# A change to a kernel

A Trainium2 kernel in Tile for eight cores. Each change is traced through the code before it is run; then its result is given, and at the end why.

## The inputs

From the reference program:

~~~python
kernel_name = 'mk_adj_resnorm_d1_adj_r2_4501f5'
~~~

The reference program's inputs, by name, type and shape, before any split over the cores:

~~~text
x: bfloat16 [8192, 128]
adj: bfloat16 [8192, 8192]
L0_gnn_Wq: bfloat16 [128, 128]
L0_gnn_bq: bfloat16 [128]
L0_gnn_Wk: bfloat16 [128, 128]
L0_gnn_bk: bfloat16 [128]
L0_gnn_Wv: bfloat16 [128, 128]
L0_gnn_bv: bfloat16 [128]
L0_gnn_Ws: bfloat16 [128, 128]
L0_gnn_bs: bfloat16 [128]
L0_gnn_Wb: bfloat16 [384, 1]
~~~

## The kernel

This version passes the check below. Lines that stand in the diff are not repeated here, as marked.

~~~python
import math
import concourse.bass as bass
import concourse.tile as tile
from concourse import mybir
BF = mybir.dt.bfloat16
F32 = mybir.dt.float32
I32 = mybir.dt.int32
ALU = mybir.AluOpType
ACT = mybir.ActivationFunctionType
AX = mybir.AxisListType
N, D, H, C = 8192, 128, 4, 32
R = N // 8
# ... lines 13 to 30 stand in the diff
    nc = tc.nc
    out = outs[0]
    pid = nc.partition_id()
    x, adj = ins["x"], ins["adj"]
    x_own = x[:, :].rearrange("(r c) f -> c r f", c=8)[bass.ds(pid, 1)]
    adj_own = adj[:, :].rearrange("(r c) m -> c r m", c=8)[bass.ds(pid, 1)]
    PS = bass.MemoryType.PSUM
    with tc.tile_pool(name="const", bufs=1) as cp:
        W = {}
        xoT = cp.tile([128, 1, R], BF, name="xoT")
        K = cp.tile([128, 64, 128], BF, name="K")
        xT = K[:].rearrange("p (o b) f -> p o (b f)", o=1)
        nc.sync.dma_start_transpose(out=xT[:, :, 0:1024], in_=x[0:1024, :])
        nc.sync.dma_start_transpose(out=xoT[:], in_=x_own[0])
        for i in range(1, 8):
            nc.sync.dma_start_transpose(out=xT[:, :, i * 1024 : (i + 1) * 1024], in_=x[i * 1024 : (i + 1) * 1024, :])
        for k in ("Wk", "Wv", "Wq", "Ws"):
            W[k] = cp.tile([128, 128], BF, name=k)
            (nc.gpsimd if k == "Ws" else nc.scalar).dma_start(out=W[k][:], in_=ins["L0_gnn_" + k][:, :])
        bq = cp.tile([128, 1], BF, name="bq")
        nc.scalar.dma_start(out=bq[:], in_=ins["L0_gnn_bq"][:].rearrange("(p o) -> p o", o=1))
        onesr = cp.tile([1, 128], BF, name="onesr")
        nc.vector.memset(onesr[:], 1.0)
        onesm = cp.tile([128, 128], BF, name="onesm")
        nc.vector.memset(onesm[:], 1.0)
        iot = cp.tile([128, 128], F32, name="iot")
        nc.gpsimd.iota(iot[:], pattern=[[1, 128]], base=0, channel_multiplier=-1, allow_small_or_imprecise_dtypes=True)
        ident = cp.tile([128, 128], F32, name="ident")
# ... lines 59 to 70 stand in the diff
        nc.gpsimd.dma_start(out=bs[:], in_=ins["L0_gnn_bs"][:].rearrange("(o p) -> o p", o=1))
        wb = cp.tile([128, 3, 128], BF, name="wb")
        nc.gpsimd.dma_start(
            out=wb[:], in_=ins["L0_gnn_Wb"][:, :].rearrange("(a f) o -> o a f", a=3).broadcast_to([128, 3, 128])
        )
        xo = cp.tile([128, 8, 128], BF, name="xo")
        nc.gpsimd.dma_start(out=xo[:], in_=x_own[0].rearrange("(t p) f -> p t f", p=128))
        w13 = cp.tile([128, 1, 128], F32, name="w13")
# ... lines 79 to 95 stand in the diff
            sl = slice(ts[0], ts[-1] + 1, ts[1] - ts[0])
            den = fs.tile([128, nt, H], F32, name="den")
# ... lines 98 to 111 stand in the diff
            nz = fs.tile([128, nt, H], F32, name="nz")
            e2.tensor_scalar(out=nz[:], in0=dz[:], scalar1=-1.0, scalar2=1.0, op0=ALU.mult, op1=ALU.add)
            of = o[:].rearrange("p t c h -> p t (c h)")
            t1 = fs.tile([128, nt, 128], F32, name="t1")
            t2 = fs.tile([128, nt, 128], F32, name="t2")
            for t in range(nt):
                e2.tensor_tensor(
                    out=t1[:, t, :].rearrange("p (c h) -> p c h", h=H),
                    in0=bvb[:].rearrange("p (h c) -> p c h", h=H),
                    in1=nz[:, t : t + 1, :].broadcast_to([128, C, H]),
                    op=ALU.mult,
                )
            e2.tensor_tensor(out=of, in0=of, in1=t1[:], op=ALU.add)
            e2.tensor_tensor(out=t1[:], in0=of, in1=w13[:].broadcast_to([128, nt, 128]), op=ALU.mult)
            e2.tensor_tensor(out=t2[:], in0=xr[:, sl, :], in1=w23[:].broadcast_to([128, nt, 128]), op=ALU.mult)
            e2.tensor_tensor(out=t1[:], in0=t1[:], in1=t2[:], op=ALU.add)
            lg = fs.tile([128, nt], F32, name="lg")
            nc.vector.reduce_sum(out=lg[:], in_=t1[:], axis=AX.X)
# ... lines 130 to 162 stand in the diff
                nc.tensor.matmul(p[:, 0 : c1 - c0], lhsT=W["Wq"][:], rhs=xoT[:, 0, c0:c1], start=True, stop=True)
                nc.vector.tensor_scalar(out=qT[:, c0:c1], in0=p[:, 0 : c1 - c0], scalar1=bq[:], scalar2=None, op0=ALU.add)
                for h in range(H):
                    eng = nc.vector if c0 == 0 else nc.gpsimd
                    eng.tensor_copy(out=Q[32 * h : 32 * h + 32, h, c0:c1], in_=qT[32 * h : 32 * h + 32, c0:c1])
            def project(i):
                p = kb.tile([128, 512], F32, name="k")
                nc.tensor.matmul(p[:], lhsT=W["Wk"][:], rhs=xT[:, 0, i * 512 : (i + 1) * 512], start=True, stop=True)
                nc.scalar.copy(out=kT[:, i * 512 : (i + 1) * 512], in_=p[:])
                p2 = vb.tile([128, 4, 128], F32, name="v")
                for j in range(4):
                    b = 4 * i + j
# ... lines 175 to 327 stand in the diff
                        seq.append(k)
            def get_at(key):
                if key not in at_of:
                    at_of[key] = load(*key)
                return at_of[key]
# ... lines 333 to 340 stand in the diff
            def stage_prep(w, ahead):
                want = max(seq.index(k) for k in keys(min(w, nW - 1))) + ahead
# ... lines 343 to 430 stand in the diff
                    nat = mb.tile([128, 2, 2, 128], F32, name="m")
                    for t in range(2):
                        for a in range(2):
# ... lines 434 to 440 stand in the diff
                    p = mb.tile([128, 512], F32, name="m")
                    nc.tensor.matmul(p[:], lhsT=W["Wk"][:], rhs=xoT[:, 0, i * 512 : (i + 1) * 512], start=True, stop=True)
                    nc.vector.tensor_reduce(out=mx[:, i : i + 1], in_=p[:], axis=AX.X, op=ALU.max, apply_absolute_value=True)
# ... lines 444 to 467 stand in the diff
                stage_prep(w, 1)
# ... lines 469 to 474 stand in the diff
                    need_blocks(w + GL + 10)
                    stage_gather(w + GL)
                if w < nW:
                    stage_scores(w)
                if w >= LAG:
                    stage_av(w - LAG)
                if w == 2:
                    for i in range(2):
                        p = mb.tile([128, 4, 128], F32, name="m")
                        for j in range(4):
                            t = 4 * i + j
                            nc.tensor.matmul(p[:, j, :], lhsT=onesr[:], rhs=bs[:], start=True, stop=False)
                            nc.tensor.matmul(
                                p[:, j, :], lhsT=xoT[:, 0, t * 128 : (t + 1) * 128], rhs=W["Ws"][:], start=False, stop=True
                            )
# ... lines 490 to 507 stand in the diff
            st4 = gd.tile([128, 8], F32, name="st4")
            nc.vector.memset(st4[:], 0.0)
            thr = gd.tile([1, 8], F32, name="thr")
            nc.vector.memset(thr[:], SAFE / SCALE)
            nc.vector.memset(thr[:, 4:5], 0.5)
            mall = gd.tile([128, 3], F32, name="mall")
            nc.vector.tensor_reduce(
                out=mall[:], in_=everyT[:, :, 256:259].rearrange("p r c -> p c r"), axis=AX.X, op=ALU.max
            )
            for h in range(H):
                nc.vector.tensor_tensor(
                    out=st4[32 * h : 32 * h + 32, h : h + 1], in0=mall[32 * h : 32 * h + 32, 1:2],
                    in1=mall[32 * h : 32 * h + 32, 2:3], op=ALU.mult,
                )
            nc.vector.tensor_copy(out=st4[:, 4:5], in_=mall[:, 0:1])
            bp = gps.tile([1, 8], F32, name="bp")
            nc.tensor.matmul(bp[:], lhsT=onesf[:], rhs=st4[:], start=True, stop=True)
            good = gd.tile([1, 8], F32, name="good")
            nc.vector.tensor_tensor(out=good[:], in0=bp[:], in1=thr[:], op=ALU.is_le)
            goodi = gd.tile([1, 1], I32, name="goodi")
            with nc.allow_low_precision(reason="0 or 1"):
# ... lines 529 to 540 stand in the diff
    PS = bass.MemoryType.PSUM
    with tc.tile_pool(name="fb", bufs=1) as fb, tc.tile_pool(name="fbp", bufs=2, space=PS) as fp:
        nat = fb.tile([128, 8, 2, 128], F32, name="natf")
        with tc.For_i(0, 8, 1) as i:
            row = i * 128
            an = fb.tile([128, N], BF, name="an")
            nc.sync.dma_start(out=an[:], in_=adj_own[0][bass.ds(row, 128), :])
            neg = fb.tile([128, N], BF, name="neg")
            nc.vector.tensor_scalar(out=neg[:], in0=an[:], scalar1=0.0, scalar2=-1e30, op0=ALU.is_equal, op1=ALU.mult)
            nc.vector.tensor_scalar(out=an[:], in0=an[:], scalar1=0.0, scalar2=None, op0=ALU.not_equal)
            qt = fb.tile([128, 128], BF, name="qt")
            nc.vector.tensor_copy(out=qt[:], in_=qT[:, bass.ds(row, 128)])
            for h in range(H):
                sm = fb.tile([128, N], F32, name="sm")
                for j in range(N // 512):
                    s = fp.tile([128, 512], F32, name="sf")
                    nc.tensor.matmul(
                        s[:], lhsT=qt[32 * h : 32 * h + 32, :], rhs=kT[32 * h : 32 * h + 32, j * 512 : (j + 1) * 512],
                        start=True, stop=True, tile_position=(32 * h, 0),
                    )
                    nc.vector.tensor_tensor(
                        out=sm[:, j * 512 : (j + 1) * 512], in0=s[:], in1=neg[:, j * 512 : (j + 1) * 512], op=ALU.add
                    )
                mx = fb.tile([128, 1], F32, name="mx")
                nc.vector.tensor_reduce(out=mx[:], in_=sm[:], axis=AX.X, op=ALU.max)
                nc.vector.tensor_scalar(out=sm[:], in0=sm[:], scalar1=mx[:], scalar2=None, op0=ALU.subtract)
                nc.scalar.activation(out=sm[:], in_=sm[:], func=ACT.Exp, scale=SCALE)
                nc.vector.tensor_tensor(out=sm[:], in0=sm[:], in1=an[:], op=ALU.mult)
                acc = fp.tile([128, 32], F32, name="af")
                for b in range(64):
                    tp = fp.tile([128, 128], F32, name="tp")
                    nc.tensor.transpose(out=tp[:], in_=sm[:, b * 128 : (b + 1) * 128], identity=ident[:])
# ... lines 573 to 585 stand in the diff
~~~

## The check

Each version is built for the chip and then run in the instruction-level simulator with its race detector on. The run must end, and the outputs must be finite and agree with the reference within bounds. A version can fail by a data race, a semaphore race, a deadlock, NaN or inf, wrong values, a read of memory that it has not written, or a refusal by the build. The simulator fills memory that was never written with NaN and refuses most reads of bytes that still belong to an earlier tile. Tile gives a tile its slot at its first write; tiles of one tag take their slots in the order in which the code first writes them, while other ready work may be reordered; a deadlock over slots is found when the kernel is built.

## Change 1, to the kernel above

~~~diff
--- before.py
+++ after.py
@@ -13,18 +13,14 @@
 RT = 64
 SCALE = 1.0 / math.sqrt(C)
 SAFE = 75.0
-A, B, L = (64, 2), (32, 1), (64, 4)
-ROWS = [
-    ["D"] * 8,
-    ["D"] * 3 + [A] * 3 + [B] * 2,
-    ["D", "D+", A] + [B] * 5,
-    ["D", A] + [B] * 6,
-    ["D", A] + [B] * 6,
-    ["D+", A] + [B] * 6,
-    ["D+"] + [B] * 7,
-    ["D+"] + [B] * 7,
+A, L = (64, 2), (64, 4)
+SLOTS = 64
+PASSES = [
+    [("D", 8, 4)] * 3 + [("H", 8, A)] * 5,
+    [("D", 8, 4), ("D", 4, A)] + [("C", 0, A)] * 4 + [("C", 0, L)] * 2,
+    [("D", 8, 4)] + [("C", 0, A)] * 2 + [("C", 0, L)] * 5,
+    [("D", 4, A), ("C", 0, A)] + [("C", 0, L)] * 6,
 ]
-PASSES = [(0, 7), (1, 6), (2, 5), (3, 4)]
 def input_shard_spec():
     return {}
 def kernel(tc, ins, outs):
@@ -59,12 +55,17 @@
         nc.vector.tensor_scalar(out=ident[:], in0=iot[:], scalar1=0.0, scalar2=None, op0=ALU.is_equal)
         tri = cp.tile([128, 128], BF, name="tri")
         nc.vector.tensor_scalar(out=tri[:], in0=iot[:], scalar1=0.0, scalar2=None, op0=ALU.is_ge)
-        slots = cp.tile([128, 64, 16], BF, name="slots")
-        nc.gpsimd.iota(slots[:], pattern=[[1, 64], [0, 16]], base=1, channel_multiplier=0, allow_small_or_imprecise_dtypes=True)
+        slots = cp.tile([128, 64, 32], BF, name="slots")
+        nc.gpsimd.iota(slots[:], pattern=[[1, 64], [0, 32]], base=1, channel_multiplier=0, allow_small_or_imprecise_dtypes=True)
         kT = cp.tile([128, N], BF, name="kT")
         qT = cp.tile([128, R], BF, name="qT")
         Q = cp.tile([128, H, R], BF, name="Q")
-        nc.gpsimd.memset(Q[:], 0.0)
+        nc.vector.memset(Q[:], 0.0)
+        V = cp.tile([128, 64, H, 64], BF, name="V")
+        nc.gpsimd.memset(V[:, :, :, 32:64], 1.0)
+        VS = [cp.tile([128, 4, H, 64], BF, name=f"VS{i}") for i in range(5)]
+        for v in VS:
+            nc.gpsimd.memset(v[:, :, :, 32:64], 1.0)
         bvb = cp.tile([128, 128], BF, name="bvb")
         nc.gpsimd.dma_start(out=bvb[:], in_=ins["L0_gnn_bv"][:].rearrange("(o p) -> o p", o=1).broadcast_to([128, 128]))
         bs = cp.tile([1, 128], BF, name="bs")
@@ -79,17 +80,11 @@
         nc.gpsimd.tensor_tensor(out=w13[:, 0, :], in0=wb[:, 0, :], in1=wb[:, 2, :], op=ALU.add)
         w23 = cp.tile([128, 1, 128], F32, name="w23")
         nc.gpsimd.tensor_tensor(out=w23[:, 0, :], in0=wb[:, 1, :], in1=wb[:, 2, :], op=ALU.subtract)
-        fin = cp.tile([128, 8, 128], BF, name="fin")
         mhalf = cp.tile([128, 8], F32, name="mhalf")
         nc.gpsimd.memset(mhalf[:], -0.5)
-        V = cp.tile([128, 64, 128], BF, name="V")
         xr = cp.tile([128, 8, 128], F32, name="xr")
-        y = cp.tile([128, 8, 128], F32, name="y")
-        mv = cp.tile([128, 8, nc.vector.BN_AGGR_DIM], F32, name="mv")
         vals = cp.tile([128, 1024], BF, name="vals")
-        lim = cp.tile([128, 1024], BF, name="lim")
         nc.gpsimd.memset(vals[:], 0.0)
-        nc.gpsimd.memset(lim[:], 0.0)
         vcol = [0]
         def epilogue(nat, ts, fs, e2, where):
             nt = len(ts)
@@ -98,14 +93,15 @@
             dz = fs.tile([128, nt, H], F32, name="dz")
             rec = fs.tile([128, nt, H], F32, name="rec")
             o = fs.tile([128, nt, C, H], F32, name="o")
-            d = nat[:, :, 1, :].rearrange("p t (h c) -> p t h c", h=H)[:, :, :, 0]
+            nat = nat.rearrange("p t a f -> p t (a f)").rearrange("p t (h c) -> p t h c", h=H)
+            d = nat[:, :, :, 32]
             nc.vector.tensor_scalar(out=dz[:], in0=d, scalar1=0.0, scalar2=None, op0=ALU.is_equal)
             nc.vector.tensor_tensor(out=den[:], in0=d, in1=dz[:], op=ALU.add)
             nc.vector.reciprocal(out=rec[:], in_=den[:])
             for t in range(nt):
                 nc.vector.tensor_tensor(
                     out=o[:, t].rearrange("p c h -> p h c"),
-                    in0=nat[:, t, 0, :].rearrange("p (h c) -> p h c", h=H),
+                    in0=nat[:, t, :, 0:32],
                     in1=rec[:, t, :].rearrange("p (h o) -> p h o", o=1).broadcast_to([128, H, C]),
                     op=ALU.mult,
                 )
@@ -130,33 +126,35 @@
             beta = fs.tile([128, nt, 1], F32, name="beta")
             nc.scalar.activation(out=beta[:, :, 0], in_=lg[:], func=ACT.Tanh, scale=0.5)
             e2.tensor_scalar(out=beta[:], in0=beta[:], scalar1=0.5, scalar2=0.5, op0=ALU.mult, op1=ALU.add)
+            y = fs.tile([128, nt, 128], F32, name="y")
             e2.tensor_tensor(out=t2[:], in0=xr[:, sl, :], in1=of, op=ALU.subtract)
             e2.tensor_tensor(out=t2[:], in0=t2[:], in1=beta[:].broadcast_to([128, nt, 128]), op=ALU.mult)
             e2.tensor_tensor(out=t2[:], in0=t2[:], in1=of, op=ALU.add)
-            e2.tensor_tensor(out=y[:, sl, :], in0=t2[:], in1=xo[:, sl, :], op=ALU.add)
+            e2.tensor_tensor(out=y[:], in0=t2[:], in1=xo[:, sl, :], op=ALU.add)
+            mv = fs.tile([128, nt, nc.vector.BN_AGGR_DIM], F32, name="mv")
             st = fs.tile([128, nt, nc.vector.BN_STATS_DIM], F32, name="st")
             rs = fs.tile([128, nt], F32, name="rs")
             for i, t in enumerate(ts):
-                nc.vector.bn_stats(out=st[:, i, :], in_=y[:, t, :])
-                nc.vector.bn_aggr(out=mv[:, t, :], in_=st[:, i, :])
-            nc.vector.tensor_scalar(out=rs[:], in0=mv[:, sl, 1], scalar1=1e-5, scalar2=None, op0=ALU.add)
+                nc.vector.bn_stats(out=st[:, i, :], in_=y[:, i, :])
+                nc.vector.bn_aggr(out=mv[:, i, :], in_=st[:, i, :])
+            nc.vector.tensor_scalar(out=rs[:], in0=mv[:, :, 1], scalar1=1e-5, scalar2=None, op0=ALU.add)
             nc.gpsimd.tensor_tensor(out=rs[:], in0=rs[:], in1=mhalf[:, 0:nt], op=ALU.pow)
             for i, t in enumerate(ts):
                 nc.vector.tensor_scalar(
-                    out=where(t), in0=y[:, t, :], scalar1=mv[:, t, 0:1], scalar2=rs[:, i : i + 1],
+                    out=where(t), in0=y[:, i, :], scalar1=mv[:, i, 0:1], scalar2=rs[:, i : i + 1],
                     op0=ALU.subtract, op1=ALU.mult,
                 )
         with tc.tile_pool(name="sp", bufs=2, space=PS) as sp, tc.tile_pool(name="kb", bufs=1, space=PS) as kb, tc.tile_pool(
             name="vb", bufs=1, space=PS
         ) as vb, tc.tile_pool(name="mb", bufs=1, space=PS) as mb, tc.tile_pool(name="ap", bufs=1, space=PS) as ap, tc.tile_pool(
-            name="adjp", bufs=16
-        ) as jp, tc.tile_pool(name="ep", bufs=4) as ep, tc.tile_pool(name="gp", bufs=2) as gpool, tc.tile_pool(
+            name="adjp", bufs=5
+        ) as jp, tc.tile_pool(name="ep", bufs=6) as ep, tc.tile_pool(name="gp", bufs=2) as gpool, tc.tile_pool(
             name="fs", bufs=1
         ) as fs:
             warm = mb.tile([128, 512], F32, name="m")
             for i in range(14):
                 nc.tensor.matmul(
-                    warm[:], lhsT=onesm[:], rhs=slots[:, 0:32, :], start=True, stop=True
+                    warm[:], lhsT=onesm[:], rhs=slots[:, 0:16, :], start=True, stop=True
                 )
             for c0, c1 in ((0, 128), (128, 512), (512, 1024)):
                 p = mb.tile([128, 512], F32, name="m")
@@ -175,153 +173,154 @@
                     nc.tensor.matmul(
                         p2[:, j, :], lhsT=xT[:, 0, b * 128 : (b + 1) * 128], rhs=W["Wv"][:], start=True, stop=True
                     )
-                nc.vector.tensor_copy(out=V[:, 4 * i : 4 * i + 4, :], in_=p2[:])
+                nc.vector.tensor_copy(
+                    out=V[:, 4 * i : 4 * i + 4, :, 0:32], in_=p2[:].rearrange("p b (h c) -> p b h c", h=H)
+                )
                 if i % 4 == 3:
                     g = i // 4
                     nc.sync.dma_start_transpose(
                         out=K[:, 16 * g : 16 * g + 16, :], in_=kT[:, g * 2048 : (g + 1) * 2048]
                     )
-            def load(t, gi):
-                at = jp.tile([128, 8, 128], BF, name="at")
+            def load(q, gi):
+                at = jp.tile([128, 8, 256], BF, name="at")
                 nc.sync.dma_start_transpose(
-                    out=at[:], in_=adj_own[0][t * 128 : (t + 1) * 128, gi * 1024 : (gi + 1) * 1024]
+                    out=at[:], in_=adj_own[0][q * 256 : (q + 1) * 256, gi * 1024 : (gi + 1) * 1024]
                 )
                 return at
-            def dense_mask(at, nb):
-                mk = jp.tile([128, 8, 128], BF, name="mk", bufs=6)
-                nc.vector.tensor_scalar(out=mk[:, 0:nb, :], in0=at[:, 0:nb, :], scalar1=0.0, scalar2=None, op0=ALU.not_equal)
-                return mk
-            def col4(out, lhsT, rhs, start, stop):
-                for q in range(4):
+            def dense_mask(at, nb, nr):
+                mk = jp.tile([128, 8, 256], BF, name="mk", bufs=3)
+                v = mk[:].rearrange("p b r -> p (b r)")[:, 0 : nb * nr].rearrange("p (b r) -> p b r", b=nb)
+                nc.vector.tensor_scalar(out=v, in0=at[:, 0:nb, 0:nr], scalar1=0.0, scalar2=None, op0=ALU.not_equal)
+                return v
+            def col2(out, lhsT, rhs, start, stop):
+                for i in range(2):
                     nc.tensor.matmul(
-                        out(q), lhsT=lhsT(q), rhs=rhs(q), start=start, stop=stop, tile_position=(0, 32 * q)
-                    )
-            def prep(at, b0, nb, cls):
-                Cs, Ww = cls
-                T = nb * 2
-                fi = gpool.tile([128, 16], I32, name="fi")
+                        out(i), lhsT=lhsT(i), rhs=rhs(i), start=start, stop=stop, tile_position=(0, 64 * i)
+                    )
+            def prep(at, b0, nb, k0, nk, Ww):
+                T = nb * nk
+                fi = gpool.tile([128, 32], I32, name="fi")
                 nc.vector.tensor_reduce(
-                    out=fi[:, 0:T].rearrange("p (b k) -> p b k", k=2),
-                    in_=at[:, b0 : b0 + nb, :].bitcast(I32).rearrange("p b (k w) -> p b k w", k=2),
+                    out=fi[:, 0:T].rearrange("p (b k) -> p b k", k=nk),
+                    in_=at[:, b0 : b0 + nb, k0 * RT : (k0 + nk) * RT].bitcast(I32).rearrange("p b (k w) -> p b k w", k=nk),
                     axis=AX.X, op=ALU.max, apply_absolute_value=True,
                 )
-                f = gpool.tile([128, 16], BF, name="f")
+                f = gpool.tile([128, 32], BF, name="f")
                 nc.vector.tensor_scalar(out=f[:, 0:T], in0=fi[:, 0:T], scalar1=0, scalar2=None, op0=ALU.not_equal)
                 ps = mb.tile([128, 512], F32, name="m")
-                fw = f[:, 0:T].rearrange("p (w j k) -> p w j k", j=Ww, k=2)
-                col4(
-                    lambda q: ps[32 * q : 32 * q + 32, 0:T], lambda q: tri[:, 32 * q : 32 * q + 32],
-                    lambda q: f[:, 0:T], True, Ww == 1,
+                fw = f[:, 0:T].rearrange("p (w j k) -> p w j k", j=Ww, k=nk)
+                col2(
+                    lambda i: ps[64 * i : 64 * i + 64, 0:T], lambda i: tri[:, 64 * i : 64 * i + 64],
+                    lambda i: f[:, 0:T], True, False,
                 )
                 for j in range(1, Ww):
-                    for i in range(j):
-                        col4(
-                            lambda q: ps[32 * q : 32 * q + 32, 0:T].rearrange("p (w j k) -> p w j k", j=Ww, k=2)[:, :, j, :],
-                            lambda q: onesm[:, 0:32], lambda q: fw[:, :, i, :], False, j == Ww - 1 and i == j - 1,
+                    for jj in range(j):
+                        col2(
+                            lambda i: ps[64 * i : 64 * i + 64, 0:T].rearrange("p (w j k) -> p w j k", j=Ww, k=nk)[:, :, j, :],
+                            lambda i: onesm[:, 0:64], lambda i: fw[:, :, jj, :], False, j == Ww - 1 and jj == j - 1,
                         )
                 c0 = vcol[0]
                 vcol[0] += T
                 assert vcol[0] <= 1024
                 val = vals[:, c0 : c0 + T]
-                nc.gpsimd.memset(lim[:, c0 : c0 + T], float(Cs))
                 nc.vector.tensor_tensor(out=val, in0=ps[:, 0:T], in1=f[:, 0:T], op=ALU.mult)
-                sel = gpool.tile([128, 64, 16], BF, name="sel", bufs=12)
-                sv = sel[:].rearrange("p c t -> p (c t)")[:, 0 : Cs * T].rearrange("p (c t) -> p c t", t=T)
+                sel = gpool.tile([128, SLOTS, 32], BF, name="sel", bufs=3)
+                sv = sel[:].rearrange("p c t -> p (c t)")[:, 0 : SLOTS * T].rearrange("p (c t) -> p c t", t=T)
                 nc.vector.tensor_tensor(
-                    out=sv,
-                    in0=slots[:, 0:Cs, 0:T],
-                    in1=val.rearrange("p (o t) -> p o t", o=1).broadcast_to([128, Cs, T]),
+                    out=sv, in0=slots[:, :, 0:T],
+                    in1=val.rearrange("p (o t) -> p o t", o=1).broadcast_to([128, SLOTS, T]),
                     op=ALU.is_equal,
                 )
                 return sv
+            nvs = [0]
             def gather(cgs):
-                n = len(cgs)
                 kp = kb.tile([128, 512], F32, name="k")
                 vp = vb.tile([128, 4, 128], F32, name="v")
                 mp = mb.tile([128, 512], F32, name="m")
-                for ci, (sv, sb, at, ab, gb, cls) in enumerate(cgs):
-                    Cs, Ww = cls
-                    for w in range(128 // Cs):
+                c = 0
+                for sv, sb, at, ab, gb, Ww, k0, nk in cgs:
+                    for w in range(2):
                         for j in range(Ww):
                             bi = w * Ww + j
-                            base = (ci * 128 + w * Cs) * 2
-                            col4(
-                                lambda q: kp[32 * q : 32 * q + 32, base : base + Cs * 2],
-                                lambda q: K[:, gb + bi, 32 * q : 32 * q + 32],
-                                lambda q: sv[:, 0:Cs, (sb + bi) * 2 : (sb + bi + 1) * 2], j == 0, j == Ww - 1,
+                            base = c * 128 + w * SLOTS * nk
+                            col2(
+                                lambda i: kp[64 * i : 64 * i + 64, base : base + SLOTS * nk],
+                                lambda i: K[:, gb + bi, 64 * i : 64 * i + 64],
+                                lambda i: sv[:, :, (sb + bi) * nk : (sb + bi + 1) * nk], j == 0, j == Ww - 1,
                             )
-                    qs = [(w, q) for w in range(128 // Cs) for q in range(Cs // 32)]
                     for dst in range(2):
-                        for k in range(2):
+                        for k in range(nk):
                             for j in range(Ww):
-                                def blk(i):
-                                    return qs[i][0] * Ww + j
                                 def lhs(i):
-                                    return sv[:, 32 * qs[i][1] : 32 * qs[i][1] + 32, (sb + blk(i)) * 2 + k]
-                                c = ci * 2 + k
+                                    return sv[:, :, (sb + i * Ww + j) * nk + k]
                                 if dst == 0:
-                                    col4(lambda i: vp[32 * i : 32 * i + 32, c, :], lhs, lambda i: V[:, gb + blk(i), :], j == 0, j == Ww - 1)
+                                    col2(
+                                        lambda i: vp[64 * i : 64 * i + 64, c + k, :], lhs,
+                                        lambda i: V[:, gb + i * Ww + j, :, 0:32], j == 0, j == Ww - 1,
+                                    )
                                 else:
-                                    col4(
-                                        lambda i: mp[32 * i : 32 * i + 32, c * RT : (c + 1) * RT], lhs,
-                                        lambda i: at[:, ab + blk(i), k * RT : (k + 1) * RT], j == 0, j == Ww - 1,
+                                    col2(
+                                        lambda i: mp[64 * i : 64 * i + 64, (c + k) * RT : (c + k + 1) * RT], lhs,
+                                        lambda i: at[:, ab + i * Ww + j, (k0 + k) * RT : (k0 + k + 1) * RT],
+                                        j == 0, j == Ww - 1,
                                     )
+                    c += nk
                 ks = gpool.tile([128, 4, 128], BF, name="ks", bufs=4)
-                nc.scalar.copy(
-                    out=ks[:, 0 : 2 * n, :].rearrange("p (g k) s -> p g k s", k=2),
-                    in_=kp[:, 0 : n * 256].rearrange("p (g s k) -> p g k s", k=2, g=n),
-                )
-                vs = gpool.tile([128, 4, 128], BF, name="vs", bufs=4)
-                nc.vector.tensor_copy(out=vs[:, 0 : n * 2, :], in_=vp[:, 0 : n * 2, :])
-                msk = gpool.tile([128, 256], BF, name="msk", bufs=4)
+                if len(cgs) == 1:
+                    nc.scalar.copy(
+                        out=ks[:, 0:nk, :].rearrange("p k (w s) -> p w k s", w=2),
+                        in_=kp[:, 0 : nk * 128].rearrange("p (w s k) -> p w k s", w=2, k=nk),
+                    )
+                else:
+                    for i in range(2):
+                        nc.scalar.copy(
+                            out=ks[:, 2 * i : 2 * i + 2, :].rearrange("p k (w s) -> p w k s", w=2),
+                            in_=kp[:, 256 * i : 256 * i + 256].rearrange("p (w s k) -> p w k s", w=2, k=2),
+                        )
+                vs = VS[nvs[0] % len(VS)]
+                nvs[0] += 1
+                nc.vector.tensor_copy(out=vs[:, 0:c, :, 0:32], in_=vp[:, 0:c, :].rearrange("p c (h v) -> p c h v", h=H))
+                msk = gpool.tile([128, 256], BF, name="msk", bufs=5)
                 nc.vector.tensor_scalar(
-                    out=msk[:, 0 : n * 128], in0=mp[:, 0 : n * 128], scalar1=0.0, scalar2=None, op0=ALU.not_equal
+                    out=msk[:, 0 : c * RT], in0=mp[:, 0 : c * RT], scalar1=0.0, scalar2=None, op0=ALU.not_equal
                 )
                 return ks, vs, msk
-            work = []
-            for pi, pair in enumerate(PASSES):
-                dense, comp = [], []
-                for side, t in enumerate(pair):
-                    cur = []
-                    for gi, cls in enumerate(ROWS[t]):
-                        if cls in ("D", "D+"):
-                            for b in range(0, 8 if cls == "D" else 4, 2):
-                                dense.append((gi, side, ("D", t, side, gi, b)))
-                        if cls == "D+":
-                            new = [(gi, 4, 0, A)]
-                        elif cls != "D":
-                            per = 128 // cls[0] * cls[1]
-                            new = [(gi, 0, per * i, cls) for i in range(8 // per)]
-                        else:
-                            new = []
-                        for cg in new:
-                            cur.append(cg)
-                            if len(cur) == 2:
-                                comp.append((cur[-1][0], side, ("C", t, side, cur)))
+            work, spec = [], {}
+            for q, row in enumerate(PASSES):
+                dense, comp, cur = [], [], []
+                for gi, (kind, nd, cls) in enumerate(row):
+                    rows = 128 if kind == "H" else 256
+                    for b in range(0, nd, 256 // rows):
+                        dense.append(("D", q, gi, b, rows))
+                    if cls != 4:
+                        b0, nb = (0, 8) if kind == "H" else (nd, 8 - nd)
+                        k0, nk = (2, 2) if kind == "H" else (0, 4)
+                        Ww = cls[1]
+                        spec[(q, gi)] = (nd, rows, b0, nb, k0, nk, Ww)
+                        for off in range(0, nb, 2 * Ww):
+                            cur.append((gi, b0, off, Ww, k0, nk))
+                            if sum(z[5] for z in cur) == 4:
+                                comp.append(("C", q, cur))
                                 cur = []
-                    if cur:
-                        comp.append((9, side, ("C", t, side, cur)))
-                dense = [z[2] for z in sorted(dense, key=lambda z: z[0])]
-                comp = [z[2] for z in sorted(comp, key=lambda z: z[0])]
-                nd, ncmp = len(dense), len(comp)
-                lead = 6 if pi == 0 else 1
-                merged = dense[:lead]
-                rest = dense[lead:]
-                di = 0
+                    else:
+                        spec[(q, gi)] = (nd, rows, 0, 0, 0, 0, 0)
+                assert not cur
+                lead = 26 if q == 0 else 1
+                merged, rest, di = dense[:lead], dense[lead:], 0
                 for i, c in enumerate(comp):
-                    upto = (i + 1) * len(rest) // (ncmp + 1)
+                    upto = (i + 1) * len(rest) // (len(comp) + 1)
                     merged += rest[di:upto]
                     di = upto
                     merged.append(c)
                 merged += rest[di:]
-                for i, s in enumerate(merged):
-                    work.append((pi, s, i == 0, i == len(merged) - 1))
+                for i, st in enumerate(merged):
+                    work.append((q, st, i == 0, i == len(merged) - 1))
             nW = len(work)
             at_of, mk_of, sel_of = {}, {}, {}
             seq = []
             def keys(w):
-                s = work[w][1]
-                return [(s[1], s[3])] if s[0] == "D" else [(s[1], c[0]) for c in s[3]]
+                st = work[w][1]
+                return [(st[1], st[2])] if st[0] == "D" else [(st[1], c[0]) for c in st[2]]
             for w in range(nW):
                 for k in keys(w):
                     if k not in seq:
@@ -333,8 +332,8 @@
             done = [0]
             prj = [0]
             def need_blocks(w):
-                s = work[min(w, nW - 1)][1]
-                hi = s[3] * 8 + s[4] + 2 if s[0] == "D" else max(c[0] for c in s[3]) * 8 + 8
+                st = work[min(w, nW - 1)][1]
+                hi = st[2] * 8 + st[3] + 2 if st[0] == "D" else max(c[0] for c in st[2]) * 8 + 8
                 while prj[0] * 4 < hi:
                     project(prj[0])
                     prj[0] += 1
@@ -343,88 +342,85 @@
                 while done[0] <= want and done[0] < len(seq):
                     key = seq[done[0]]
                     done[0] += 1
-                    t, gi = key
                     at = get_at(key)
-                    cls = ROWS[t][gi]
-                    if cls in ("D", "D+"):
-                        mk_of[key] = dense_mask(at, 8 if cls == "D" else 4)
-                    if cls != "D":
-                        b0, nb, c = (4, 4, A) if cls == "D+" else (0, 8, cls)
-                        sel_of[key] = (prep(at, b0, nb, c), b0)
-                for key in seq[done[0] : done[0] + 4]:
+                    nd, rows, b0, nb, k0, nk, Ww = spec[key]
+                    if nd:
+                        mk_of[key] = dense_mask(at, nd, rows)
+                    if nb:
+                        sel_of[key] = prep(at, b0, nb, k0, nk, Ww)
+                for key in seq[done[0] : done[0] + 2]:
                     get_at(key)
             gat, ems, accs = {}, {}, {}
             def stage_gather(w):
-                s = work[w][1]
-                if s[0] == "C":
-                    _, t, side, cs = s
-                    cgs = []
-                    for gi, b0, off, cls in cs:
-                        sv, sb0 = sel_of[(t, gi)]
-                        cgs.append((sv, b0 + off - sb0, at_of[(t, gi)], b0 + off, gi * 8 + b0 + off, cls))
-                    gat[w] = gather(cgs)
+                st = work[w][1]
+                if st[0] == "C":
+                    gat[w] = gather(
+                        [
+                            (sel_of[(st[1], gi)], off, at_of[(st[1], gi)], b0 + off, gi * 8 + b0 + off, Ww, k0, nk)
+                            for gi, b0, off, Ww, k0, nk in st[2]
+                        ]
+                    )
             def stage_scores(w):
-                s = work[w][1]
-                t = s[1]
-                ps = sp.tile([128, 2, 2, 256], F32, name="s")
-                if s[0] == "D":
-                    n = 256
-                    for bi in range(2):
-                        b = s[3] * 8 + s[4] + bi
+                st = work[w][1]
+                q = st[1]
+                ps = sp.tile([128, 1024], F32, name="s")
+                e = ep.tile([128, 1024], BF, name="e")
+                if st[0] == "D":
+                    rows = st[4]
+                    p4 = ps[:].rearrange("p (h c) -> p h c", h=H)
+                    for bi in range(256 // rows):
+                        b = st[2] * 8 + st[3] + bi
                         for hp in range(2):
-                            col4(
-                                lambda q: ps[32 * q : 32 * q + 32, hp, :, bi * 128 : bi * 128 + 128],
-                                lambda q: kT[:, b * 128 + 32 * q : b * 128 + 32 * q + 32],
-                                lambda q: Q[:, 2 * hp : 2 * hp + 2, t * 128 : (t + 1) * 128], True, True,
+                            col2(
+                                lambda i: p4[64 * i : 64 * i + 64, 2 * hp : 2 * hp + 2, bi * rows : (bi + 1) * rows],
+                                lambda i: kT[:, b * 128 + 64 * i : b * 128 + 64 * i + 64],
+                                lambda i: Q[:, 2 * hp : 2 * hp + 2, q * 256 : q * 256 + rows], True, True,
                             )
-                    m = mk_of[(t, s[3])][:, s[4] : s[4] + 2, :].rearrange("p b r -> p (b r)")
+                    nb = 256 // rows
+                    m = mk_of[(q, st[2])][:, st[3] : st[3] + nb, :].rearrange("p b r -> p (b r)")
+                    m = m.rearrange("p (o c) -> p o c", o=1).broadcast_to([128, H, 256])
+                    ev = e[:].rearrange("p (h c) -> p h c", h=H)
                 else:
                     ks, vs, msk = gat[w]
-                    n = 128 * len(s[3])
-                    for c in range(n // RT):
-                        r0 = t * 128 + (c % 2) * RT
-                        for hp in range(2):
-                            col4(
-                                lambda q: ps[32 * q : 32 * q + 32, hp, :, c * RT : (c + 1) * RT],
-                                lambda q: ks[:, c, 32 * q : 32 * q + 32],
-                                lambda q: Q[:, 2 * hp : 2 * hp + 2, r0 : r0 + RT], True, True,
+                    c = 0
+                    for gi, b0, off, Ww, k0, nk in st[2]:
+                        for k in range(nk):
+                            r0 = q * 256 + (k0 + k) * RT
+                            col2(
+                                lambda i: ps[64 * i : 64 * i + 64, c * 256 : (c + 1) * 256].rearrange("p (h r) -> p h r", h=H),
+                                lambda i: ks[:, c, 64 * i : 64 * i + 64],
+                                lambda i: Q[:, :, r0 : r0 + RT], True, True,
                             )
-                    m = msk[:, 0:n]
-                e = ep.tile([128, 4, 256], BF, name="e")
-                psv = ps[:].rearrange("p a b c -> p (a b) c")
-                nc.scalar.activation(out=e[:, :, 0:n], in_=psv[:, :, 0:n], func=ACT.Exp, scale=SCALE)
-                em = ep.tile([128, 4, 256], BF, name="em")
-                eng = nc.vector if s[0] == "D" else nc.gpsimd
-                eng.tensor_tensor(
-                    out=em[:, :, 0:n], in0=e[:, :, 0:n],
-                    in1=m.rearrange("p (o c) -> p o c", o=1).broadcast_to([128, 4, n]), op=ALU.mult,
-                )
-                ems[w] = em
+                            c += 1
+                    m = msk[:].rearrange("p (c o r) -> p c o r", c=4, o=1).broadcast_to([128, 4, H, RT])
+                    ev = e[:].rearrange("p (c h r) -> p c h r", c=4, h=H)
+                nc.scalar.activation(out=e[:], in_=ps[:], func=ACT.Exp, scale=SCALE)
+                eng = nc.vector if st[0] == "D" else nc.gpsimd
+                eng.tensor_tensor(out=ev, in0=ev, in1=m, op=ALU.mult)
+                ems[w] = ev
             def stage_av(w):
-                pi, s, first, last = work[w]
+                q, st, first, last = work[w]
                 if first:
-                    accs[pi] = ap.tile([128, 2, 256], F32, name="acc")
-                acc, em, side = accs[pi], ems[w], s[2]
-                if s[0] == "D":
-                    segs = [(bi * 128, 128, 0, V[:, s[3] * 8 + s[4] + bi, :]) for bi in range(2)]
-                    dens = [(0, 128, 0), (128, 128, 0)]
+                    accs[q] = ap.tile([128, 2, 256], F32, name="acc")
+                acc, em = accs[q], ems[w]
+                if st[0] == "D":
+                    rows = st[4]
+                    segs = [
+                        (0, rows, V[:, st[2] * 8 + st[3] + bi], em[:, :, bi * rows : (bi + 1) * rows])
+                        for bi in range(256 // rows)
+                    ]
                 else:
-                    vs = gat[w][1]
-                    nch = 2 * len(s[3])
-                    segs = [(c * RT, RT, (c % 2) * RT, vs[:, c, :]) for c in range(nch)]
-                    dens = [(i * 128, 128, 0) for i in range(len(s[3]))]
-                for i, (c0, n, a0, v) in enumerate(segs):
-                    a = side * 128 + a0
-                    col4(
-                        lambda q: acc[32 * q : 32 * q + 32, 0, a : a + n], lambda q: v[:, 32 * q : 32 * q + 32],
-                        lambda q: em[:, q, c0 : c0 + n], first and i == 0, False,
-                    )
-                for i, (c0, n, a0) in enumerate(dens):
-                    a = side * 128 + a0
-                    col4(
-                        lambda q: acc[32 * q : 32 * q + 32, 1, a : a + n], lambda q: onesm[:, 0:32],
-                        lambda q: em[:, q, c0 : c0 + n], False, last and i == len(dens) - 1,
-                    )
+                    segs, vs = [], gat[w][1]
+                    for gi, b0, off, Ww, k0, nk in st[2]:
+                        for k in range(nk):
+                            segs.append(((k0 + k) * RT, RT, vs[:, len(segs)], em[:, len(segs)]))
+                for i, (a, n, v, r) in enumerate(segs):
+                    for hp in range(2):
+                        col2(
+                            lambda k: acc[64 * k : 64 * k + 64, hp, a : a + n], lambda k: v[:, 2 * hp + k, :],
+                            lambda k: r[:, 2 * hp + k, :], first and i == 0 and hp == 0,
+                            last and i == len(segs) - 1 and hp == 1,
+                        )
                 if last:
                     oT = fs.tile([128, 2, 256], F32, name="oT")
                     nc.vector.tensor_copy(out=oT[:], in_=acc[:])
@@ -434,7 +430,7 @@
                             nc.tensor.transpose(
                                 out=nat[:, t, a, :], in_=oT[:, a, t * 128 : (t + 1) * 128], identity=ident[:]
                             )
-                    epilogue(nat[:], PASSES[pi], fs, nc.vector if pi == 3 else nc.gpsimd, place)
+                    epilogue(nat[:], [2 * q, 2 * q + 1], fs, nc.vector if q == 3 else nc.gpsimd, place)
             def guard():
                 mx = fs.tile([128, 2], F32, name="mx")
                 for i in range(2):
@@ -444,24 +440,23 @@
                 nc.vector.tensor_reduce(out=tail[:, 2, 1:2], in_=mx[:], axis=AX.X, op=ALU.max)
                 nc.vector.tensor_reduce(out=tail[:, 2, 2:3], in_=qT[:], axis=AX.X, op=ALU.max, apply_absolute_value=True)
             def overflow():
-                ov = fs.tile([128, 1024], BF, name="ov")
-                nc.vector.tensor_tensor(out=ov[:], in0=vals[:], in1=lim[:], op=ALU.is_gt)
-                nc.vector.tensor_reduce(out=tail[:, 2, 0:1], in_=ov[:], axis=AX.X, op=ALU.max)
+                vm = fs.tile([128, 1], F32, name="vm")
+                nc.vector.tensor_reduce(out=vm[:], in_=vals[:], axis=AX.X, op=ALU.max)
+                nc.vector.tensor_scalar(out=tail[:, 2, 0:1], in0=vm[:], scalar1=float(SLOTS), scalar2=None, op0=ALU.is_gt)
             tail = cp.tile([128, 3, 128], BF, name="tail")
             nc.gpsimd.memset(tail[:, 2, :], 0.0)
             head = cp.tile([128, 6, 128], BF, name="head")
-            everyH = cp.tile([128, 8, 6 * 128], BF, name="everyH")
             everyT = cp.tile([128, 8, 3 * 128], BF, name="everyT")
             def exchange(dst, src):
                 with tc.collective(replica_groups=[list(range(8))], shared_outs=[dst[:]], sems=1) as cc:
                     (recv,) = cc.sems
                     cc.remote_dma_broadcast_einops(
-                        dst[:], src[:].rearrange("p t f -> p (t f)"), remote_sem=recv, repeat="R p f -> S p R f"
+                        dst[:], src.rearrange("p t f -> p (t f)"), remote_sem=recv, repeat="R p f -> S p R f"
                     )
                     cc.wait_inc(recv, 16, acquire=[dst[:]])
             ov4 = out[:, :].rearrange("(t p r) f -> p r t f", t=8, p=128, r=8)
             def place(t):
-                return tail[:, t - 3, :] if t in (3, 4) else head[:, t if t < 3 else t - 2, :]
+                return tail[:, t - 6, :] if t >= 6 else head[:, t, :]
             GL, LAG = 3, 2
             need_blocks(0)
             for w in range(GL):
@@ -469,6 +464,7 @@
                 need_blocks(w)
                 stage_gather(w)
             last0 = [w for w in range(nW) if work[w][0] == 3][0]
+            xch = [last0 + 5, last0 + 7, last0 + 9]
             for w in range(nW + LAG):
                 stage_prep(w + GL, 3)
                 if w + GL < nW:
@@ -490,18 +486,20 @@
                         nc.scalar.copy(out=xr[:, 4 * i : 4 * i + 4, :], in_=p[:])
                 if w == 30:
                     guard()
-                if w == last0 + 12:
-                    exchange(everyH, head)
+                if w in xch:
+                    j = xch.index(w)
+                    ex = fs.tile([128, 8, 256], BF, name="ex")
+                    exchange(ex, head[:, 2 * j : 2 * j + 2, :])
                     for r in range(8):
-                        hv = everyH[:, r, :].rearrange("p (t f) -> p t f", t=6)
-                        nc.sync.dma_start(out=ov4[:, r, 0:3], in_=hv[:, 0:3])
-                        nc.sync.dma_start(out=ov4[:, r, 5:8], in_=hv[:, 3:6])
+                        nc.sync.dma_start(
+                            out=ov4[:, r, 2 * j : 2 * j + 2], in_=ex[:, r, :].rearrange("p (t f) -> p t f", t=2)
+                        )
                 if w == nW - 3:
                     overflow()
-            exchange(everyT, tail)
+            exchange(everyT, tail[:])
             for r in range(8):
                 eng = nc.sync if r % 2 == 0 else nc.scalar
-                eng.dma_start(out=ov4[:, r, 3:5], in_=everyT[:, r, 0:256].rearrange("p (t f) -> p t f", t=2))
+                eng.dma_start(out=ov4[:, r, 6:8], in_=everyT[:, r, 0:256].rearrange("p (t f) -> p t f", t=2))
         with tc.tile_pool(name="gd", bufs=1) as gd, tc.tile_pool(name="gps", bufs=1, space=PS) as gps:
             onesf = gd.tile([128, 1], F32, name="onesf")
             nc.vector.memset(onesf[:], 1.0)
@@ -529,12 +527,11 @@
                 nc.vector.tensor_reduce(out=goodi[:], in_=good[:], axis=AX.X, op=ALU.min)
             flag = nc.values_load(goodi[0:1, 0:1], min_val=0, max_val=1)
             with tc.If(flag < 1):
-                exact_rows(tc, nc, adj_own, kT, qT, V, ident, epilogue, fin)
                 with tc.tile_pool(name="fx", bufs=1) as fx:
                     full = fx.tile([128, 8, 128], BF, name="full")
-                    nc.vector.tensor_copy(out=full[:], in_=fin[:])
+                    exact_rows(tc, nc, adj_own, kT, qT, V, ident, epilogue, full)
                     every = fx.tile([128, 8, 1024], BF, name="every")
-                    exchange(every, full)
+                    exchange(every, full[:])
                     for r in range(8):
                         nc.sync.dma_start(out=ov4[:, r], in_=every[:, r, :].rearrange("p (t f) -> p t f", t=8))
 def exact_rows(tc, nc, adj_own, kT, qT, V, ident, epilogue, fin):
@@ -573,13 +570,13 @@
                     eT = fb.tile([128, 128], BF, name="eT", bufs=2)
                     nc.scalar.copy(out=eT[:], in_=tp[:])
                     nc.tensor.matmul(
-                        acc[:], lhsT=eT[:], rhs=V[:, b, 32 * h : 32 * h + 32], start=b == 0, stop=b == 63
+                        acc[:], lhsT=eT[:], rhs=V[:, b, h, 0:32], start=b == 0, stop=b == 63
                     )
                 nc.vector.tensor_copy(
-                    out=nat[:, bass.ds(i, 1), 0, 32 * h : 32 * h + 32], in_=acc[:].rearrange("p (o c) -> p o c", o=1)
+                    out=nat[:, bass.ds(i, 1), h // 2, 64 * (h % 2) : 64 * (h % 2) + 32], in_=acc[:].rearrange("p (o c) -> p o c", o=1)
                 )
                 nc.vector.tensor_reduce(
-                    out=nat[:, bass.ds(i, 1), 1, 32 * h : 32 * h + 1],
+                    out=nat[:, bass.ds(i, 1), h // 2, 64 * (h % 2) + 32 : 64 * (h % 2) + 33],
                     in_=sm[:].rearrange("p (o m) -> p o m", o=1), axis=AX.X, op=ALU.add,
                 )
         epilogue(nat[:], list(range(8)), fb, nc.vector, lambda t: fin[:, t, :])
~~~

### Trace

1. Hunks in order.
   - The class tables become `PASSES` with `SLOTS = 64`. `slots` widens to [128,64,32].
   - The `Q` memset moves to VectorE. `V` becomes [128,64,H,64] with ones in 32:64, and five `VS` tiles are added.
   - `fin`, `lim`, `y`, `mv` and `everyH` leave `cp`.
   - The epilogue reads denominators at column 32 of 64 per head.
   - `at` and `mk` are 256 rows wide with 5 and 3 slots. `sel` has 3 slots, `e` 6 and `msk` 5; `em` is gone.
   - `col4` becomes `col2` (64 columns).
   - One head exchange becomes three through `ex`. The fallback now runs inside pool `fx`.

2. PSUM banks. `ps` is 1024 fp32, so two banks, times 2 = 4. `k`, `v`, `m` and `acc` take one each, total 8. The dense score writes `p4[..., 2 * hp : 2 * hp + 2, ...]`, at most 512 columns inside bank hp. A compact chunk writes 256 columns at c*256. No matmul crosses a bank.

3. Work list by hand.
   - Pass 0: 24 + 20 dense and 5 comps. Lead is 26, rest 18, `upto` 3,6,9,12,15: 49 items.
   - Pass 1: 12 dense, 11 comps, strictly alternating: 23.
   - Pass 2: 8 dense, 9 comps: D C D C D C C D C D C C D C D C D, 17.
   - Pass 3: 4 dense, 9 comps: D CCC D CCC D CCC D, 13.
   - So `nW` is 102 and `last0` 89. `assert not cur` holds, since nk=2 groups pair within one gi and nk=4 groups stand alone.

4. Is `VS` overwritten before its reader? `vs = VS[nvs[0] % len(VS)]` is a plain rotation, so program order decides. `stage_gather(w + GL)` comes before `stage_av(w - LAG)`, which makes six work items live, w-2 to w+3. Six consecutive comps would overwrite the oldest. The densest six-item window in step 3 is CCC D CC, with five comps. Five buffers suffice exactly. `ks` and `msk` end at the scores, so at most four are live against 4 and 5.

5. `at` slots (5) against tag "m", whose single slot is taken in code order by prep's `ps` before gather's `mp`. A cycle needs prep of key i+3 to wait for `at` i-2, held by a gather written later.
   - First trip, w=0: preps reach key 3 and loads key 5; `at` 5 needs `at` 0, freed by its mask.
   - Middle: work 50, C(1,1), index 9, preps index 12, needing `at` 7; its gather is work 45.
   - Work 73, index 17, preps 20, needing `at` 15; its gather is work 70.
   - Pass 3: work 94, index 26, preps 29, needing `at` 24; its gather is work 90.
   - Loads at i+4 and i+5 can wait without holding "m".

   Comps visit keys in order, so no cycle forms.

6. `sel` (3) and `mk` (3). `sel` (1,4) waits for `sel` (1,1), read by gather 50, written just after that prep. Its `ps` is freed earlier, by `op=ALU.mult` into `vals`, so gather 50 gets "m". Masks run (0,0..7),(1,0),(1,1),(2,0),(3,0): (2,0) needs (0,7), and (3,0) needs (1,0), whose last score is in pass 1. Both are freed by earlier scores.

7. Gather indexing. `base = c * 128 + w * SLOTS * nk`: nk=4 gives 0 and 256; two nk=2 groups give 0,128,256,384. Each j group finishes before the next opens on those quadrants, so `start` clears no partial sum. The ks copy order (w s k) to (k, w s) matches `vp` and `mp`, where i selects the window. The inner variable is renamed `jj`, so `lambda i` does not capture the wrong index. `vcol` ends at 80+16+192+224+240 = 752, under 1024.

8. Prep and accumulation. `tri` opens the columns; the ones matmuls add on the same quadrants. In `acc`, `first and i == 0 and hp == 0` clears both 64-row halves once; hp=1 finds clear bits and overwrites, as the Trainium skill describes for a `first_mm` over bank by quadrant. The first item of every pass is a 256-row dense block, so every column is initialized.

9. Layout into the epilogue. `acc[64 * k : ..., hp]` uses `v[:, 2 * hp + k, :]`, 32 values then 32 ones. The transposed flat index is hp*128+64k+c, i.e. head*64+c, which is the new view; column 32 is the sum. The fallback writes `h // 2, 64 * (h % 2) + 32`, the same place. PSUM reads stay on VectorE; GpSimd sees only SBUF tiles.

10. First reads. `V[..., 32:64]` and each `VS` are memset in setup; 0:32 is written by `project` and the vs copy. K for C(0,3), blocks 24-31, needs projects to 32 blocks; at iteration 26 `need_blocks(39)` asks for 50. C(0,6) at 38 needs 64, which iteration 35 requested through work 48.

11. Exchanges. They sit at w = 94, 96, 98; the pass 2 epilogue is at w = 90, so head tiles 0 to 5 are written. Could a peer overwrite `ex` while it drains? It is passed as `shared_outs`, peers wait for the collective's ready signal, and the slot's earlier reads are tracked by Tile. `place` sends 6 and 7 to `tail`, matching `ov4[:, r, 6:8]`. Overflow at w=99 follows the last prep, at w=93.

12. SBUF. In the main phase `cp` is about 112 KiB and the loop pools about 75. In the fallback, bytes with 128-byte rounding: `cp` 114176, `gd` about 768, `full` 2048, `fb` 74624 plus epilogue 17664 (including y 4096), total 209280 against about 212,800. It fits by about 3,500. `every` adds 16384 but is first written after `fb` closes. If its space were held from the opening of `fx`, the sum would exceed the limit; a slot is given at first write, so the printed code does not show that.

13. Weighing. No certain fault was found. The riskiest new access is the `VS` rotation, closed by the pass 3 pattern D CCC D, with at most five comps in six. The remaining risk is the fallback's tight space. Overflow of 64 slots would only select the exact path. A pass is forecast.

Verdict before the run: it passes the check (chance of passing: 71 in 100).

### Result

The version was refused by the build.

~~~text
ValueError: Not enough space for pool "fb" with 89.625 kb per partition, max_allocated=0 in MemoryType.SB. There was 78.34375 kb per partition left
Pool allocated at kernel.py:587
~~~

## Trying a fix

The message says that pool "fb" needs 89.625 kb and finds 78.34375 kb, 11.28125 kb too little. Recounted with tiles rounded to 32 bytes, `exact_rows` puts 74528 bytes in "fb" and `epilogue` 17248, in all 91776 bytes, which is 89.625 kb. The change moved the `exact_rows` call inside `fx`. That pool holds `full` at 2048 bytes and `every` at 16384, and the refusal fits only if both are reserved when `fx` opens. Step 12 counted `every` from its first write after "fb" closes. A slot is given at first write, but the pool's space is held earlier. A repair can keep those 16 kb out of pools open around "fb". A pool for `every`, opened after `exact_rows` returns, does this and keeps `full` as the direct output.

~~~diff
--- before.py
+++ after.py
@@ -531,8 +531,9 @@
                     full = fx.tile([128, 8, 128], BF, name="full")
                     exact_rows(tc, nc, adj_own, kT, qT, V, ident, epilogue, full)
-                    every = fx.tile([128, 8, 1024], BF, name="every")
-                    exchange(every, full[:])
-                    for r in range(8):
-                        nc.sync.dma_start(out=ov4[:, r], in_=every[:, r, :].rearrange("p (t f) -> p t f", t=8))
+                    with tc.tile_pool(name="fy", bufs=1) as fy:
+                        every = fy.tile([128, 8, 1024], BF, name="every")
+                        exchange(every, full[:])
+                        for r in range(8):
+                            nc.sync.dma_start(out=ov4[:, r], in_=every[:, r, :].rearrange("p (t f) -> p t f", t=8))
 def exact_rows(tc, nc, adj_own, kT, qT, V, ident, epilogue, fin):
     PS = bass.MemoryType.PSUM
~~~

With `every` outside `fx`, "fb" finds 94.34375 kb and needs 89.625, which leaves 4.71875 kb. The 16 kb of "fy" then fit in the space "fb" has released. Before the change `every` was also opened after "fb" closed, so remote writes into reused space bring no new pattern. The remaining risk is a fault that the refusal hid, in slot order, the three exchanges through `ex`, or the `VS` rotation. A pass is likelier than not. Chance of passing: 77 in 100.

The patched version passed the check.

The run confirms that the pools now fit and that the check passes; it was not run on a chip. The patch cures the refusal and gives up no part of the change, since `full` stays the direct output. The result does not show whether the `tc.If(flag < 1)` arm was taken. The 17248 bytes for `epilogue` assume 2 and 6 elements for the two BN constants, which are not printed.

## Why change 1 failed

The deciding rule is read from the message and borne out by the passing run: a pool claims its whole size for as long as it is open, wherever its tiles are first written.

In the kernel before the change the same `full` and `every` were safe, because `exact_rows` returned before `fx` was opened.

On a chip. The build refuses this version, so no program exists and nothing reaches a chip.

The trace in hindsight. Step 12 went wrong. It formed the total without `every`, named the deciding condition, "If its space were held from the opening of `fx`, the sum would exceed the limit", and then dismissed it with "a slot is given at first write". That rule says when a tile gets one of its pool's slots. The step carried it over, unchecked, to when the pool claims its space.

Adding 16384 to the step's own 209280 gives 225664, above about 212,800, a gap far too large for rounding to close.

The step's 128-byte rounding was also too coarse. The message fits 32 bytes, so the printed `gd` tiles take 192, not 768, and `fb` with the epilogue 91776, not 92288. The patched version's margin is 4832 bytes by the message, where the step claimed about 3,500. Step 13 then called the space tight but ranked the `VS` rotation above it.

To carry over. When a change moves a call that opens a large pool inside another pool's `with`, add the outer pool at its full size, tiles written only after the call included.
